# A change to a kernel

A Trainium2 kernel in raw Bass. Each change is traced through the code before it is run; then its result is given, and at the end why.

## The inputs

From the reference program:

~~~python
kernel_name = 'mk_sandwich_d1_jaxref_r4_e4b3e1'
~~~

The reference program's inputs, by name, type and shape:

~~~text
L0_attn_x: float32 [8, 512, 256]
L0_attn_W_qkv: float32 [768, 256]
L0_attn_W_o: float32 [256, 256]
L0_attn_W_LTM: float32 [16, 16, 16]
L0_attn_V_gs: float32 [16]
L0_attn_V_T0: float32 [16]
L0_attn_beta_tau: float32 [16]
L0_attn_beta_gm: float32 [16]
L0_attn_C_ch: float32 [16]
L0_attn_gamma: float32 [16]
L0_attn_alpha_ppd: float32 [1]
L0_attn_IC_threshold: float32 [1]
L0_ffn_W_fc: float32 [1024, 256]
L0_ffn_W_proj: float32 [256, 1024]
~~~

## The kernel

This version passes the check below. Parts that the changes do not touch are left out, as marked.

~~~python
from contextlib import ExitStack
import numpy as np
import concourse.bass as bass
from concourse import mybir
F32 = mybir.dt.float32
F32R = mybir.dt.float32r
BF16 = mybir.dt.bfloat16
ALU = mybir.AluOpType
ACT = mybir.ActivationFunctionType
AX = mybir.AxisListType
B, L, D, H, DK, F = 8, 512, 256, 16, 16, 1024
P = 128
KT = D // P
HALVES = KT
HH = H // HALVES
TILES = L // P
FT = F // P
GRP = 4
SLOTS = 16
HS = SLOTS // HALVES
NS = 4
NZ = 4
NV = 8
NU = 3
LN_EPS = 1e-5
STEPS, BETA, THRESHOLD = 5, 0.9, 1.0
def spike_count(y):
    mem, spikes = np.float32(0), 0
    for _ in range(STEPS):
        reset = np.float32(mem - np.float32(THRESHOLD) > 0)
        mem = np.float32(np.float32(BETA) * mem + y) - reset * np.float32(THRESHOLD)
        spikes += int(mem - np.float32(THRESHOLD) > 0)
    return spikes
def spike_drives():
    out = []
    for k in range(1, STEPS + 1):
        low, high = np.float32(0), np.float32(2)
        while np.nextafter(low, high, dtype=np.float32) < high:
            mid = np.float32((low + high) / 2)
            low, high = (mid, high) if spike_count(mid) < k else (low, mid)
        out.append(float(low))
    return out
DRIVES = spike_drives()
BELOW_ONE = float(np.nextafter(np.float32(1), np.float32(0)))
def step_features(s):
    j = s % HS
    first = j // 2 + 8 * (j % 2)
    return s // HS, (first, first + 4)
def build(nc, x, w_qkv, w_o, w_fc, w_proj, w_ltm, head_params, shared_params, ident, head_mask, pick, out):
    ctx = ExitStack()
    with ctx:
        def sb(name, shape, dt=F32):
            return ctx.enter_context(nc.sbuf_tensor(name, shape, dt))
        def ps(name, shape):
            return ctx.enter_context(nc.psum_tensor(name, shape, F32))
        def sem(name):
            return ctx.enter_context(nc.semaphore(name))
        wqkv_s = sb("wqkv_s", [P, 2, KT, 3 * D], F32R)
        wfc_s = sb("wfc_s", [P, 2, KT, F], F32R)
        wo_sb = sb("wo_sb", [P, HALVES, D])
        wproj_sb = sb("wproj_sb", [P, FT, D])
        ident_sb = sb("ident_sb", [P, P])
        mask_sb = sb("mask_sb", [P, HH])
        mean_sb = sb("mean_sb", [P, HH])
        ones_sb = sb("ones_sb", [P, P])
        osum = sb("osum", [P, HALVES])
        wt = sb("wt", [P, HALVES * DK])
        hp = sb("hp", [P, 6, HALVES])
        shp = sb("shp", [P, 2])
        vn = sb("vn", [P, HALVES * DK])
        absv, zt, goc, marg, signm, sp_v, t0, t1, t2 = (
            sb(name, [P, HALVES * DK]) for name in "absv zt goc marg signm sp_v t0 t1 t2".split())
        gvt = sb("gvt", [P, HALVES])
        rch = sb("rch", [P, HALVES])
        ret = sb("ret", [P, HALVES * DK])
        coef = sb("coef", [P, HALVES * DK])
        wblk = sb("wblk", [P, HALVES, DK, HH])
        summer = sb("summer", [P, HALVES, 4, GRP, 4 * HH])
        eps_sb = sb("eps_sb", [P, 2])
        ksum = sb("ksum", [P, KT, H])
# ... lines 81 to 83 left out
        rdev = [sb(f"rdev{i}", [P, TILES]) for i in range(4)]
        nmr = sb("nmr", [P, TILES])
        squares = {n: sb(f"squares{n}", [P, TILES]) for n in (1, 4)}
        spread = {n: sb(f"spread{n}", [P, TILES]) for n in (1, 4)}
        twice_mean = sb("twice_mean", [P, TILES])
        eight = sb("eight", [P, TILES])
        minus_half = sb("minus_half", [P, TILES])
        xa = sb("xa", [P, TILES, D])
        xf = sb("xf", [P, KT, L])
        xt = sb("xt", [P, 2, KT, L], F32R)
        kc = sb("kc", [P, L])
        ksq = sb("ksq", [P, L])
        kdev = sb("kdev", [P, TILES * HH])
        krd = sb("krd", [P, TILES * HH])
        krx = sb("krx", [P, TILES, DK, HH])
        kf = sb("kf", [P, L])
        qf = sb("qf", [P, HALVES, L])
        vf = sb("vf", [P, HALVES, L])
        vrep = sb("vrep", [P, NV, L])
        v_rows = nc.dram_tensor("v_rows", (2 * HALVES, P, L), F32, kind="Internal").ap()
        state = sb("state", [P, NS, 2, L])
        prod = sb("prod", [P, NZ, 2, L])
        yt = sb("yt", [P, HALVES, L])
        oo = sb("oo", [P, TILES, D])
        x1 = [sb(f"x1_{i}", [P, TILES, D]) for i in range(2)]
        x1f = sb("x1f", [P, KT, L])
        x1t = sb("x1t", [P, 2, KT, L], F32R)
        hr = sb("hr", [P, 2, L])
        ht = sb("ht", [P, FT, L])
        yf = sb("yf", [P, TILES, D])
        spk = sb("spk", [P, TILES, D])
        sign = sb("sign", [P, 2, STEPS, 2, D], BF16)
        drive_sb = sb("drive_sb", [P, STEPS])
        ident_b = sb("ident_b", [P, P], BF16)
        wfc_raw = ht[:, :, :].rearrange("p f l -> p (f l)")[:, 0:KT * F].rearrange("p (t n) -> p t n", t=KT)
        wqkv_raw = state[:, :, :, :].rearrange("p z i l -> p (z i l)")[:, 0:KT * 3 * D].rearrange(
            "p (t n) -> p t n", t=KT)
        p_u = [ps(f"p_u{i}", [P, L]) for i in range(NU)]
        p_k = ps("p_k", [P, L])
        p_y = ps("p_y", [P, L])
        p_a = ps("p_a", [P, L])
        p_c = [ps(f"p_c{i}", [P, L]) for i in range(2)]
        S = {name: sem(name) for name in """
            x_in wv_in wkq_in params_in tables_in weights_in again_in out_done
            setup_ready setup_exp centred wv_high wv_low wk_high wk_low wq_high wq_low wide_high wide_low
            halves_set ones_ready wv_mean wv_centred wkq_mean wkq_centred wide_mean wide_copied wide_centred wo_mean wo_centred tables_done setup_step
            n1_stats n1_var n1_dev n1_step n1_done  xt_turned xt_done xt_high xt_low
            k_proj k_sq k_var k_dev k_rdev k_spread k_scale k_done k_bank  v_proj v_done  q_proj q_done
            v_out hebb_done state_done prod_done sum_done y_done
            o_proj o_done n2_stats n2_var n2_dev n2_step n2_done x1_done
            n3_stats n3_var n3_dev n3_step n3_done  x1_turned x1t_done x1t_high x1t_low
            up_done relu_done h_done down_done yf_done
            sign_done count_done spk_done n4_stats n4_var n4_dev n4_step n4_offset n4_done pool_step res_done""".split()}
        v_in = [sem(f"v_in{i}") for i in range(NV)]
        def at(value):
            return max(value, 0) if isinstance(value, int) else value
        def run(iteration):
            iteration(0, True, False, False, True)
            iteration(1, True, True, False, True)
            iteration(2, True, True, True, True)
            for g in range(3, B - 1):
                iteration(g, True, True, True, True)
            iteration(B - 1, True, True, True, False)
            iteration(B, False, True, True, False)
            iteration(B + 1, False, False, True, False)
        def tokens(u):
            return slice(u * P, (u + 1) * P)
        def heads_inside(a):
            return a.rearrange("(h e) n -> e h n", e=DK)
        def heads_first(w):
            return w.rearrange("p (c h e) -> p c h e", h=HH, e=DK)
        def heads_last(w):
            return w.rearrange("p (c e h) -> p c h e", h=HH, e=DK)
        def by_tile(a, b):
            return a[b * L:(b + 1) * L, :].rearrange("(u p) d -> p u d", p=P)
        PASSES = ((0, 0), (0, 1), (1, 0))
        block = ctx.enter_context(nc.Block())
        @block.sync
        def _(sp):
            w_rows = w_qkv.rearrange("(t p) n -> p t n", p=P)
            sp.dma_start(xa[:, :, :], by_tile(x, 0)).then_inc(S["x_in"], 16)
            sp.dma_start(ident_sb[:, :], ident).then_inc(S["tables_in"], 16)
            sp.dma_start(wqkv_raw[:, :, 2 * D:3 * D], w_rows[:, :, 2 * D:3 * D]).then_inc(S["wv_in"], 16)
            sp.dma_start(wqkv_raw[:, :, 0:2 * D], w_rows[:, :, 0:2 * D]).then_inc(S["wkq_in"], 16)
            sp.dma_start(wfc_raw, w_fc.rearrange("(t p) n -> p t n", p=P)).then_inc(S["weights_in"], 16)
            sp.dma_start(wo_sb[:, :, :], w_o.rearrange("(t p) n -> p t n", p=P)).then_inc(S["weights_in"], 16)
            sp.dma_start(wproj_sb[:, :, :], w_proj.rearrange("(t p) n -> p t n", p=P)).then_inc(S["weights_in"], 16)
            def load_x(b):
                sp.wait_ge(S["xt_turned"], at(KT * b))
                sp.dma_start(xa[:, :, :], by_tile(x, b)).then_inc(S["x_in"], 16)
            def store_v(b, half):
                sp.wait_ge(S["v_done"], at(2 * b + half + 1))
                sp.dma_start(v_rows[(2 * b + half) % 4], vf[:, half, :]).then_inc(S["v_out"], 16)
            def spread_v(b, s):
                half, features = step_features(s)
                if s % HS == 0:
                    sp.wait_ge(S["v_out"], 16 * (2 * b + half + 1))
                for i, d in enumerate(features):
                    n = 2 * (SLOTS * b + s) + i
                    sp.wait_ge(S["hebb_done"], at(n - NV + 1))
                    rows = v_rows[(2 * b + half) % 4, d * HH:(d + 1) * HH, :]
                    sp.dma_start(vrep[:, n % NV, :], rows.unsqueeze(0).broadcast_to([DK, HH, L])).then_inc(
                        v_in[n % NV], 16)
            def store_out(b):
                sp.wait_ge(S["res_done"], at(b + 1))
                sp.dma_start(by_tile(out, b), x1[b % 2][:, :, :]).then_inc(S["out_done"], 16)
            def load_again(b):
                sp.wait_ge(S["out_done"], at(16 * (b - 1)))
                sp.dma_start(x1[b % 2][:, :, :], by_tile(x, b)).then_inc(S["again_in"], 16)
            load_x(1)
            store_v(0, 0)
            for g in range(B):
                for s in range(SLOTS):
                    spread_v(g, s)
                    if s == 4: store_v(g, 1)
# ... lines 199 to 205 left out
            store_out(B - 1)
            sp.wait_ge(S["out_done"], at(16 * B))
        @block.tensor
        def _(pe):
            def turn_x(b, t):
                pe.wait_ge(S["k_done"], at(2 * b))
                pe.wait_ge(S["xt_done"], at(KT * b + t))
                pe.wait_ge(S["n1_done"], at(TILES * (b + 1)))
                for u in range(TILES):
                    last = pe.transpose(p_a[:, tokens(u)], xa[:, u, t * P:(t + 1) * P], ident_sb[:, :])
                last.then_inc(S["xt_turned"], 1)
            def project(b, first_col, done, bank=p_a):
                for t in range(KT):
                    for i, j in PASSES:
                        last = pe.matmul(bank[:, :], wqkv_s[:, i, t, first_col:first_col + P], xt[:, j, t, :],
                                         start=(t == i == j == 0), stop=(t == KT - 1 and i == 1))
                last.then_inc(S[done], 1)
            def project_v(b, half):
                pe.wait_ge(S["xt_low"], at(KT * (b + 1)))
                pe.wait_ge(S["k_done"], at(2 * b + half))
                project(b, 2 * D + half * P, "v_proj")
            def project_k(b, half):
                pe.wait_ge(S["v_done"], at(2 * b + half + 1))
                project(b, D + half * P, "k_proj")
            def project_q(b, half):
                pe.wait_ge(S["k_dev"], at(2 * b + half + 1))
                project(b, half * P, "q_proj")
            def key_variance(b, half):
                pe.wait_ge(S["k_sq"], at(2 * b + half + 1))
                for u in range(TILES):
                    last = pe.matmul(p_a[:, u * HH:(u + 1) * HH], ksq[:, u * P:(u + 1) * P], mean_sb[:, :],
                                     start=True, stop=True)
                last.then_inc(S["k_var"], 1)
            def key_scale(b, half):
                pe.wait_ge(S["k_spread"], at(2 * b + half + 1))
                pe.wait_ge(S["q_done"], at(2 * b + half + 1))
                for u in range(TILES):
                    scale = krx[:, u, :, :].rearrange("p e h -> p (e h)")
                    last = pe.transpose(p_a[:, tokens(u)], scale, ident_sb[:, :])
                last.then_inc(S["k_scale"], 1)
            def sums(b, m):
                half, dl = m // 4, m % 4
                if dl == 0:
                    pe.wait_ge(S["y_done"], at(2 * b + half))
                    pe.wait_ge(S["q_done"], at(2 * b + half + 1))
                    pe.matmul(p_y[:, :], wblk[:, half, :, :].rearrange("p d h -> p (d h)"), qf[:, half, :],
                              start=True, stop=False, skip_group_check=True)
                pe.wait_ge(S["prod_done"], at(SLOTS * b + 2 * m + 2))
                for grp in range(GRP):
                    s = 2 * m + grp // 2
                    last = pe.matmul(p_y[32 * grp:32 * grp + 32, :], summer[:, half, dl, grp, :],
                                     prod[:, s % NZ, grp % 2, :], start=False, stop=(dl == 3),
                                     skip_group_check=True)
                last.then_inc(S["sum_done"], 1)
            def project_out(b, t):
                pe.wait_ge(S["relu_done"], at(FT * b - 1 + t))
                pe.wait_ge(S["y_done"], at(2 * (b + 1)))
                for i in range(2):
                    for half in range(HALVES):
                        last = pe.matmul(p_c[(t + 1) % 2][:, i * D:(i + 1) * D], yt[:, half, tokens(2 * t + i)],
                                         wo_sb[:, half, :], start=(half == 0), stop=(half == HALVES - 1))
                last.then_inc(S["o_proj"], 1)
            def down(b, u, next_too):
                if u == 0: pe.wait_ge(S["h_done"], at(FT * (b + 1)))
                if u < 2 and next_too: pe.wait_ge(S["o_done"], at(2 * (b + 1) + u + 1))
                if u >= 2: pe.wait_ge(S["yf_done"], at(TILES * b + u - 1))
                for f in range(FT):
                    last = pe.matmul(p_c[(u + 1) % 2][:, 0:D], ht[:, f, tokens(u)], wproj_sb[:, f, :],
                                     start=(f == 0), stop=(f == FT - 1))
                last.then_inc(S["down_done"], 1)
            def count_spikes(b, pair):
                pe.wait_ge(S["sign_done"], at(2 * b + pair + 1))
                pe.wait_ge(S["yf_done"], at(TILES * b + 3 + pair))
                for j in range(STEPS):
                    last = pe.matmul(p_c[(pair + 1) % 2][:, :], ident_b[:, :], sign[:, pair, j, :, :],
                                     start=(j == 0), stop=(j == STEPS - 1))
                last.then_inc(S["count_done"], 1)
            def turn_x1(b, t):
                pe.wait_ge(S["n3_done"], at(TILES * (b + 1)))
                pe.wait_ge(S["o_done"], at(2 * (b + 1)))
                pe.wait_ge(S["spk_done"], at(2 * (b - 1) + t + 1))
                for u in range(TILES):
                    last = pe.transpose(p_c[(t + 1) % 2][:, tokens(u)], oo[:, u, t * P:(t + 1) * P], ident_sb[:, :])
                last.then_inc(S["x1_turned"], 1)
            def up(b, f):
                pe.wait_ge(S["x1t_low"], at(KT * (b + 1)))
                pe.wait_ge(S["relu_done"], at(FT * b + f - 1))
                for t in range(KT):
                    for i, j in PASSES:
                        last = pe.matmul(p_c[(f + 1) % 2][:, :], wfc_s[:, i, t, f * P:(f + 1) * P], x1t[:, j, t, :],
                                         start=(t == i == j == 0), stop=(t == KT - 1 and i == 1))
                last.then_inc(S["up_done"], 1)
            def column_means(bank, src, done):
                for t in range(KT):
                    last = pe.matmul(bank, ones_sb[:, :], src[:, t, :], start=(t == 0), stop=(t == KT - 1))
                last.then_inc(S[done], 1)
# ... lines 302 to 319 left out
            pe.wait_ge(S["tables_done"], 1)
            def iteration(g, now, before, two_before, after):
                b, b1, b2 = g + 1, g - 1, g - 2
                for s in range(SLOTS):
                    if g == 0 and s == 1:
                        pe.wait_ge(S["weights_in"], 48)
                        pe.wait_ge(S["v_done"], 1)
                        column_means(p_c[0][:, :], wfc_raw[:, :, 0:L], "wide_mean")
                        column_means(p_c[1][:, :], wfc_raw[:, :, L:F], "wide_mean")
                    if g == 1 and s == 1:
                        pe.wait_ge(S["wo_centred"], 1)
                        pe.wait_ge(S["wide_centred"], 2)
                    if g == 1 and s == 9: pe.wait_ge(S["wide_low"], 4)
                    if before and s in (0, 1): sums(b1, 6 + s)
                    if now and s >= 4 and s % 2 == 0: sums(g, (s - 4) // 2)
                    if now:
                        if s == 0: project_v(g, 1)
                        if s == 1: project_k(g, 1)
                        if s == 2: key_variance(g, 1)
                    if before and s == 2:
                        project_out(b1, 0)
                        project_out(b1, 1)
                    if now and s == 3: project_q(g, 1)
                    if now and s == 5: key_scale(g, 1)
                    if after and s == 6: turn_x(b, 0)
                    if two_before and 3 <= s < 7: down(b2, s - 3, before)
                    if after:
                        if s == 7: turn_x(b, 1)
                        if s == 10: project_v(b, 0)
                        if s == 11: project_k(b, 0)
                        if s == 13: project_q(b, 0)
                        if s == 14: key_scale(b, 0)
                    if two_before and s in (8, 9): count_spikes(b2, s - 8)
                    if before and s == 9:
                        turn_x1(b1, 0)
                        turn_x1(b1, 1)
                    if after and not before and s == 11: key_variance(b, 0)
                    if before:
                        if s == 10: up(b1, 0)
                        if s == 11:
                            up(b1, 1)
                            if after: key_variance(b, 0)
                            up(b1, 2)
                        if s == 13:
                            up(b1, 3)
                            up(b1, 4)
                        if s == 14: up(b1, 5)
                        if s == 15:
                            up(b1, 6)
                            up(b1, 7)
            run(iteration)
        @block.scalar
        def _(act):
# ... lines 373 to 379 left out
            def deviation(n, b):
                act.wait_ge(S[f"n{n}_var"], at(b + 1))
                if n in (1, 4):
                    eps = eps_sb[:, 1:2] if n == 4 else eps_sb[:, 0:1]
                    nc.scalar.activation(dev[n - 1][:, :], squares[n][:, :], ACT.Sqrt, bias=eps, scale=1.0 / D).then_inc(
                        S[f"n{n}_dev"], 1)
                else:
                    nc.scalar.activation(dev[n - 1][:, :], moments[n - 1][:, :, 1], ACT.Sqrt, bias=eps_sb[:, 0:1]).then_inc(
                        S[f"n{n}_dev"], 1)
            def norm(n, b, src, dst, used, count):
                act.wait_ge(S[f"n{n}_step"], at(b + 1))
                act.wait_ge(S[used], at(count))
                for u in range(TILES):
                    nc.scalar.activation(dst[:, u, :], src[:, u, :], ACT.Identity,
                                         scale=rdev[n - 1][:, u:u + 1]).then_inc(S[f"n{n}_done"], 1)
            def norm4(b):
                act.wait_ge(S["n4_offset"], at(b + 1))
                for u in range(TILES):
                    nc.scalar.activation(spk[:, u, :], spk[:, u, :], ACT.Identity, scale=rdev[3][:, u:u + 1],
                                         bias=nmr[:, u:u + 1]).then_inc(S["n4_done"], 1)
            def copy(src, dst, ready, count, done):
                act.wait_ge(S[ready], at(count))
                nc.scalar.copy(dst, src).then_inc(S[done], 1)
            def norm1(b):
                norm(1, b, xa, xa, "x_in", 16 * (b + 1))
            def copy_xt(b, t):
                act.wait_ge(S["xt_low"], at(KT * (b - 1) + t + 1))
                copy(p_a[:, :], xf[:, t, :], "xt_turned", KT * b + t + 1, "xt_done")
                copy(xf[:, t, :], xt[:, 0, t, :], "xt_done", KT * b + t + 1, "xt_high")
            def square_k(b, half):
                act.wait_ge(S["k_proj"], at(2 * b + half + 1))
                act.wait_ge(S["k_done"], at(2 * b + half))
                nc.scalar.copy(kc[:, :], p_a[:, :])
                nc.scalar.activation(ksq[:, :], p_a[:, :], ACT.Square).then_inc(S["k_sq"], 1)
            def key_deviation(b, half):
                act.wait_ge(S["k_var"], at(2 * b + half + 1))
                nc.scalar.activation(kdev[:, :], p_a[:, 0:TILES * HH], ACT.Sqrt, bias=eps_sb[:, 0:1]).then_inc(
                    S["k_dev"], 1)
            def spread_k(b, half):
                act.wait_ge(S["k_rdev"], at(2 * b + half + 1))
                act.wait_ge(S["k_scale"], at(2 * b + half))
                scale = krd[:, :].rearrange("p (u h) -> p u h", h=HH).unsqueeze(2)
                nc.scalar.copy(krx[:, :, :, :], scale.broadcast_to([P, TILES, DK, HH])).then_inc(S["k_spread"], 1)
            def copy_v(b, half):
                act.wait_ge(S["v_out"], at(16 * (2 * (b - 1) + half + 1)))
                copy(p_a[:, :], vf[:, half, :], "v_proj", 2 * b + half + 1, "v_done")
            def copy_key(b, half):
                act.wait_ge(S["hebb_done"], DK * (2 * b + half))
                copy(kf[:, :], p_k[:, :], "k_done", 2 * b + half + 1, "k_bank")
            def copy_q(b, half):
                act.wait_ge(S["prod_done"], at(SLOTS * (b - 1) + HS * (half + 1)))
                copy(p_a[:, :], qf[:, half, :], "q_proj", 2 * b + half + 1, "q_done")
            def copy_y(b, half):
                act.wait_ge(S["o_proj"], at(2 * b))
                copy(p_y[:, :], yt[:, half, :], "sum_done", HS * b + 4 * (half + 1), "y_done")
            def copy_o(b, t):
                act.wait_ge(S["x1_turned"], at(KT * b))
                copy(p_c[(t + 1) % 2][:, :], oo[:, 2 * t:2 * t + 2, :].rearrange("p u d -> p (u d)"), "o_proj",
                     2 * b + t + 1, "o_done")
            def copy_x1t(b, t):
                act.wait_ge(S["x1t_low"], at(KT * (b - 1) + t + 1))
                copy(p_c[(t + 1) % 2][:, :], x1f[:, t, :], "x1_turned", KT * b + t + 1, "x1t_done")
                copy(x1f[:, t, :], x1t[:, 0, t, :], "x1t_done", KT * b + t + 1, "x1t_high")
            def hidden(b, f):
                act.wait_ge(S["up_done"], at(FT * b + f + 1))
                act.wait_ge(S["h_done"], at(FT * b + f - 1))
                nc.scalar.activation(hr[:, f % 2, :], p_c[(f + 1) % 2][:, :], ACT.Relu).then_inc(S["relu_done"], 1)
                act.wait_ge(S["relu_done"], at(FT * b + f + 1))
                nc.scalar.activation(ht[:, f, :], hr[:, f % 2, :], ACT.Square).then_inc(S["h_done"], 1)
            def copy_yf(b, u):
                act.wait_ge(S["sign_done"], at(2 * (b - 1) + u // 2 + 1))
                copy(p_c[(u + 1) % 2][:, 0:D], yf[:, u, :], "down_done", TILES * b + u + 1, "yf_done")
            def signs(b, pair):
                act.wait_ge(S["yf_done"], at(TILES * b + 2 * (pair + 1)))
                act.wait_ge(S["count_done"], at(2 * (b - 1) + pair + 1))
                for j in range(STEPS):
                    last = nc.scalar.activation(sign[:, pair, j, :, :], yf[:, 2 * pair:2 * pair + 2, :], ACT.Sign,
                                                bias=drive_sb[:, j:j + 1], scale=BELOW_ONE)
                last.then_inc(S["sign_done"], 1)
            def copy_count(b, pair):
                act.wait_ge(S["res_done"], at(b))
                copy(p_c[(pair + 1) % 2][:, :], spk[:, 2 * pair:2 * pair + 2, :].rearrange("p u d -> p (u d)"),
                     "count_done", 2 * b + pair + 1, "spk_done")
            def centre_out():
                act.wait_ge(S["wo_mean"], 1)
                for half in range(HALVES):
                    last = nc.scalar.activation(wo_sb[:, half, :], wo_sb[:, half, :], ACT.Identity,
                                                bias=osum[:, half:half + 1])
                last.then_inc(S["wo_centred"], 1)
# ... lines 469 to 471 left out
            act.wait_ge(S["wv_centred"], 1)
            nc.scalar.copy(wqkv_s[:, 0, :, 2 * D:3 * D], wqkv_raw[:, :, 2 * D:3 * D]).then_inc(S["wv_high"], 1)
            copy_xt(0, 0)
            copy_xt(0, 1)
            act.wait_ge(S["wkq_centred"], 1)
            for t in range(KT):
                last = nc.scalar.copy(heads_last(wqkv_s[:, 0, t, D:2 * D]), heads_first(wqkv_raw[:, t, D:2 * D]))
            last.then_inc(S["wk_high"], 1)
            copy(p_c[0][:, :], vf[:, 0, :], "v_proj", 1, "v_done")
            for t in range(KT):
                last = nc.scalar.copy(heads_last(wqkv_s[:, 0, t, 0:D]), heads_first(wqkv_raw[:, t, 0:D]))
            last.then_inc(S["wq_high"], 1)
            act.wait_ge(S["setup_ready"], 2)
            nc.scalar.activation(ret[:, :], goc[:, :], ACT.Exp, scale=-1.0)
            nc.scalar.activation(signm[:, :], marg[:, :], ACT.Tanh).then_inc(S["setup_exp"], 1)
            square_k(0, 0)
            key_deviation(0, 0)
            copy(p_c[1][:, :], qf[:, 0, :], "q_proj", 1, "q_done")
            spread_k(0, 0)
            copy_key(0, 0)
            def iteration(g, now, before, two_before, after):
                b, b1, b2 = g + 1, g - 1, g - 2
                for s in range(SLOTS):
                    if g == 0 and s in (3, 4):
                        copy(p_c[s - 3][:, :], hr[:, s - 3, :], "wide_mean", s - 2, "wide_copied")
                    if g == 0 and s == 9:
                        act.wait_ge(S["wide_centred"], 2)
                        nc.scalar.copy(wfc_s[:, 0, :, :], wfc_raw).then_inc(S["wide_high"], 1)
                    if g == 0 and s == 15: centre_out()
                    if s == 0:
                        if now and before: copy_key(g, 0)
                        if now: copy_v(g, 1)
                        if two_before:
                            hidden(b2, 6)
                            hidden(b2, 7)
                    if s == 1:
                        if now: square_k(g, 1)
                    if s == 2:
                        if after: deviation(1, b)
                        if before: copy_y(b1, 1)
                        if now: key_deviation(g, 1)
                    if s == 3:
                        if before:
                            copy_o(b1, 0)
                            copy_o(b1, 1)
                        if now: copy_q(g, 1)
                        if after: norm1(b)
                    if s == 4:
                        if before: deviation(2, b1)
                        if now: spread_k(g, 1)
                        if two_before: copy_yf(b2, 0)
                    if s == 5:
# ... lines 524 to 532 left out
                    if s == 8:
                        if now: copy_key(g, 1)
                        if after: copy_xt(b, 1)
                        if two_before: copy_yf(b2, 3)
# ... lines 537 to 566 left out
        def _(dve):
            v = nc.vector
            steps = [0]
            def step(ins):
                steps[0] += 1
                ins.then_inc(S["setup_step"], 1)
                dve.wait_ge(S["setup_step"], steps[0])
            def statistics(n, b, src, ready, count):
                dve.wait_ge(S[ready], at(count))
                dve.wait_ge(S[f"n{n}_var"], at(b))
                for u in range(TILES):
                    last = v.bn_stats(stats[n - 1][:, u, :], src[:, u, :])
                last.then_inc(S[f"n{n}_stats"], 1)
            def moments_of(n, b):
                dve.wait_ge(S[f"n{n}_stats"], at(b + 1))
                dve.wait_ge(S[f"n{n}_step"], at(b))
                for u in range(TILES):
                    last = v.bn_aggr(moments[n - 1][:, u, :], stats[n - 1][:, u, :])
                last.then_inc(S[f"n{n}_var"], 1)
            def scales(n, b):
                dve.wait_ge(S[f"n{n}_dev"], at(b + 1))
                dve.wait_ge(S[f"n{n}_done"], at(TILES * b))
                v.reciprocal(rdev[n - 1][:, :], dev[n - 1][:, :]).then_inc(S[f"n{n}_step"], 1)
            def mean_out():
                dve.wait_ge(S["weights_in"], 48)
                step(v.tensor_reduce(osum[:, :], wo_sb[:, :, :], AX.X, ALU.add))
                v.tensor_scalar(osum[:, :], osum[:, :], -1.0 / D, None, ALU.mult).then_inc(S["wo_mean"], 1)
            def key_reciprocal(b, half):
                dve.wait_ge(S["k_dev"], at(2 * b + half + 1))
                dve.wait_ge(S["k_spread"], at(2 * b + half))
                v.reciprocal(krd[:, :], kdev[:, :]).then_inc(S["k_rdev"], 1)
            def norm_k(b, half):
                dve.wait_ge(S["k_scale"], at(2 * b + half + 1))
                dve.wait_ge(S["k_bank"], at(2 * b + half))
                v.tensor_tensor(kf[:, :], p_a[:, :], kc[:, :], ALU.mult).then_inc(S["k_done"], 1)
            def hebbian(b, s, i):
                n = 2 * (SLOTS * b + s) + i
                dve.wait_ge(v_in[n % NV], 16 * (n // NV + 1))
                dve.wait_ge(S["state_done"], at(n - NU + 1))
                if s % HS == 0 and i == 0:
                    dve.wait_ge(S["k_bank"], at(2 * b + s // HS + 1))
                v.tensor_tensor(p_u[n % NU][:, :], vrep[:, n % NV, :], p_k[:, :], ALU.mult).then_inc(
                    S["hebb_done"], 1)
            def scan(b, s, i):
                half, features = step_features(s)
                r = half * DK + features[i]
                n = 2 * (SLOTS * b + s) + i
                dve.wait_ge(S["hebb_done"], n + 1)
                if i == 0:
                    dve.wait_ge(S["prod_done"], at(SLOTS * b + s + 1 - NS))
                v.tensor_tensor_scan(state[:, s % NS, i, :], ret[:, r:r + 1].broadcast_to([P, L]),
                                     p_u[n % NU][:, :], 0.0, ALU.mult, ALU.add).then_inc(S["state_done"], 1)
            v.memset(eps_sb[:, 0:1], LN_EPS)
            v.memset(eps_sb[:, 1:2], LN_EPS * (2 * STEPS) ** 2)
            for j in range(STEPS):
                v.memset(drive_sb[:, j:j + 1], -DRIVES[j])
            v.memset(eight[:, :], 8.0)
            v.memset(minus_half[:, :], -0.5).then_inc(S["halves_set"], 1)
            v.memset(ones_sb[:, :], 1.0 / D).then_inc(S["ones_ready"], 1)
            step(v.memset(summer[:, :, :, :, :], 0.0))
            dve.wait_ge(S["params_in"], 48)
            step(v.tensor_tensor(gvt[:, :], hp[:, 0, :], hp[:, 1, :], ALU.subtract))
            for half in range(HALVES):
                hs = slice(half * DK, (half + 1) * DK)
                last = v.tensor_scalar(vn[:, hs], wt[:, hs], gvt[:, half:half + 1], None, ALU.add)
            step(last)
            step(v.tensor_scalar(absv[:, :], vn[:, :], -1.0, None, ALU.mult))
            v.tensor_tensor(absv[:, :], absv[:, :], vn[:, :], ALU.max).then_inc(S["setup_ready"], 1)
            statistics(1, 0, xa, "x_in", 16)
            moments_of(1, 0)
            scales(1, 0)
            dve.wait_ge(S["setup_exp"], 1)
            step(v.tensor_scalar(t0[:, :], zt[:, :], 2.0, None, ALU.add))
            step(v.reciprocal(t0[:, :], t0[:, :]))
            step(v.tensor_tensor(t0[:, :], t0[:, :], zt[:, :], ALU.mult))
            step(v.tensor_tensor(t1[:, :], t0[:, :], t0[:, :], ALU.mult))
            step(v.tensor_scalar(t2[:, :], t1[:, :], 1.0 / 15, None, ALU.mult))
            dve.wait_ge(S["wv_mean"], 1)
            v.tensor_tensor(wqkv_raw[:, :, 2 * D:3 * D], wqkv_raw[:, :, 2 * D:3 * D],
                            p_u[0][:, 0:D].unsqueeze(1).broadcast_to([P, KT, D]), ALU.subtract).then_inc(
                S["wv_centred"], 1)
            dve.wait_ge(S["tables_in"], 32)
            dve.wait_ge(S["wkq_in"], 16)
            kw = wqkv_raw[:, :, D:2 * D].rearrange("p t (h e) -> p t h e", e=DK)
            for t in range(KT):
                last = v.tensor_reduce(ksum[:, t, :], kw[:, t, :, :], AX.X, ALU.add)
            step(last)
            step(v.tensor_scalar(ksum[:, :, :], ksum[:, :, :], 1.0 / DK, None, ALU.mult))
            for t in range(KT):
                v.tensor_tensor(kw[:, t, :, :], kw[:, t, :, :], ksum[:, t, :].unsqueeze(2).broadcast_to([P, H, DK]),
# ... lines 657 to 664 left out
            step(v.reciprocal(rch[:, :], hp[:, 4, :]))
            dve.wait_ge(S["wkq_mean"], 1)
            v.tensor_tensor(wqkv_raw[:, :, 0:2 * D], wqkv_raw[:, :, 0:2 * D],
                            p_u[1][:, 0:2 * D].unsqueeze(1).broadcast_to([P, KT, 2 * D]), ALU.subtract).then_inc(
                S["wkq_centred"], 1)
            for half in range(HALVES):
# ... lines 671 to 675 left out
            def low_weights(first_col, high, low):
                cols = slice(first_col, first_col + D)
                dve.wait_ge(S[high], 1)
                for t in range(KT):
                    last = v.tensor_tensor(heads_last(wqkv_s[:, 1, t, cols]), heads_first(wqkv_raw[:, t, cols]),
                                           heads_last(wqkv_s[:, 0, t, cols]).bitcast(F32), ALU.subtract)
                last.then_inc(S[low], 1)
# ... lines 683 to 686 left out
            step(v.scalar_tensor_tensor(t2[:, :], vn[:, :], 0.0, zt[:, :], ALU.is_ge, ALU.max))
            step(v.tensor_tensor(t1[:, :], t1[:, :], t2[:, :], ALU.mult))
            dve.wait_ge(S["setup_exp"], 2)
            for half in range(HALVES):
                hs = slice(half * DK, (half + 1) * DK)
                step(v.scalar_tensor_tensor(t0[:, hs], sp_v[:, hs], hp[:, 3, half:half + 1], t1[:, hs], ALU.mult,
                                            ALU.mult))
            for half in range(HALVES):
                hs = slice(half * DK, (half + 1) * DK)
                step(v.scalar_tensor_tensor(coef[:, hs], signm[:, hs], hp[:, 5, half:half + 1], t0[:, hs], ALU.mult,
                                            ALU.mult))
            mask = mask_sb[:, :].unsqueeze(1)
            for half in range(HALVES):
                hs = slice(half * DK, (half + 1) * DK)
                v.tensor_tensor(wblk[:, half, :, :], mask.broadcast_to([P, DK, HH]),
                                wt[:, hs].unsqueeze(2).broadcast_to([P, DK, HH]), ALU.mult)
                for dl in range(4):
                    by_group = coef[:, hs].rearrange("p (g l) -> p g l", g=GRP)[:, :, dl]
                    last = v.tensor_tensor(summer[:, half, dl, :, dl * HH:(dl + 1) * HH],
                                           mask.broadcast_to([P, GRP, HH]),
                                           by_group.unsqueeze(2).broadcast_to([P, GRP, HH]), ALU.mult)
            last.then_inc(S["tables_done"], 1)
            key_reciprocal(0, 0)
            norm_k(0, 0)
            def iteration(g, now, before, two_before, after):
                b, b1, b2 = g + 1, g - 1, g - 2
                for s in range(SLOTS):
                    first = s % HS == 0
                    if now and not first: hebbian(g, s, 0)
                    if s > 0 and now: scan(g, s - 1, 1)
                    if s == 0 and before: scan(b1, SLOTS - 1, 1)
                    if after and s == 0 and g > 0: statistics(1, b, xa, "x_in", 16 * (b + 1))
                    if before and s == 8: scales(3, b1)
                    if now:
                        if first: hebbian(g, s, 0)
                        hebbian(g, s, 1)
                        scan(g, s, 0)
                    if g == 0 and s == 0: statistics(1, b, xa, "x_in", 16 * (b + 1))
                    if after and s == 3: scales(1, b)
                    if now and s == 4: key_reciprocal(g, 1)
                    if before and s == 4:
                        statistics(2, b1, oo, "o_done", 2 * (b1 + 1))
                        moments_of(2, b1)
                    if before and s == 5: scales(2, b1)
                    if now and s == 6: norm_k(g, 1)
                    if before and s == 7:
                        statistics(3, b1, x1[b1 % 2], "x1_done", b1 + 1)
                        moments_of(3, b1)
                    if two_before and s == 10: statistics(4, b2, spk, "spk_done", 2 * (b2 + 1))
                    if two_before and s == 13: scales(4, b2)
                    if g == 0 and s == 13: mean_out()
                    if after and s == 13: key_reciprocal(b, 0)
                    if after and s == 15: norm_k(b, 0)
            run(iteration)
        @block.gpsimd
        def _(pool):
            p = nc.gpsimd
            def read(b, s):
                pool.wait_ge(S["state_done"], at(2 * (SLOTS * b + s + 1)))
                pool.wait_ge(S["sum_done"], at(HS * b + s // 2 - 1))
                if s % HS == 0:
                    pool.wait_ge(S["q_done"], at(2 * b + s // HS + 1))
                p.tensor_tensor(prod[:, s % NZ, :, :], state[:, s % NS, :, :],
                                qf[:, s // HS, :].unsqueeze(1).broadcast_to([P, 2, L]), ALU.mult).then_inc(
                    S["prod_done"], 1)
            def add_attention(b):
                pool.wait_ge(S["n2_done"], at(TILES * (b + 1)))
                pool.wait_ge(S["again_in"], at(16 * (b + 1)))
                p.tensor_tensor(x1[b % 2][:, :, :], x1[b % 2][:, :, :], oo[:, :, :], ALU.add).then_inc(S["x1_done"], 1)
            def add_feed_forward(b):
                pool.wait_ge(S["n4_done"], at(TILES * (b + 1)))
                p.tensor_tensor(x1[b % 2][:, :, :], x1[b % 2][:, :, :], spk[:, :, :], ALU.add).then_inc(S["res_done"], 1)
            def rest(value, high, low, ready, count, done):
                pool.wait_ge(S[ready], at(count))
                p.tensor_tensor(low, value, high.bitcast(F32), ALU.subtract).then_inc(S[done], 1)
            def low_x(b, t):
                rest(xf[:, t, :], xt[:, 0, t, :], xt[:, 1, t, :], "xt_high", KT * b + t + 1, "xt_low")
            def low_x1(b, t):
                rest(x1f[:, t, :], x1t[:, 0, t, :], x1t[:, 1, t, :], "x1t_high", KT * b + t + 1, "x1t_low")
            rest(wqkv_raw[:, :, 2 * D:3 * D], wqkv_s[:, 0, :, 2 * D:3 * D], wqkv_s[:, 1, :, 2 * D:3 * D], "wv_high", 1,
                 "wv_low")
            steps = [0]
            def step(ins):
                steps[0] += 1
                ins.then_inc(S["pool_step"], 1)
                pool.wait_ge(S["pool_step"], steps[0])
            def moments_of(n, b):
                pool.wait_ge(S[f"n{n}_stats"], at(b + 1))
                pool.wait_ge(S[f"n{n}_dev"], at(b))
                means = [stats[n - 1][:, :, i] for i in (1, 4)]
                sums = [stats[n - 1][:, :, i] for i in (2, 5)]
                if n == 4:
                    p.tensor_tensor(twice_mean[:, :], means[0], means[1], ALU.add)
                p.tensor_tensor(squares[n][:, :], sums[0], sums[1], ALU.add)
                step(p.tensor_tensor(spread[n][:, :], means[0], means[1], ALU.subtract))
                step(p.tensor_tensor(spread[n][:, :], spread[n][:, :], eight[:, :], ALU.mult))
                step(p.tensor_tensor(spread[n][:, :], spread[n][:, :], spread[n][:, :], ALU.mult))
                p.tensor_tensor(squares[n][:, :], squares[n][:, :], spread[n][:, :], ALU.add).then_inc(S[f"n{n}_var"], 1)
            def spike_offsets(b):
                pool.wait_ge(S["n4_step"], at(b + 1))
                pool.wait_ge(S["n4_done"], at(TILES * b))
                step(p.tensor_tensor(twice_mean[:, :], twice_mean[:, :], minus_half[:, :], ALU.mult))
                p.tensor_tensor(nmr[:, :], twice_mean[:, :], rdev[3][:, :], ALU.mult).then_inc(S["n4_offset"], 1)
            pool.wait_ge(S["halves_set"], 1)
            low_x(0, 0)
            low_x(0, 1)
            def centre_wide(part):
                cols = slice(part * L, (part + 1) * L)
                pool.wait_ge(S["wide_copied"], part + 1)
                p.tensor_tensor(wfc_raw[:, :, cols], wfc_raw[:, :, cols],
                                hr[:, part, :].unsqueeze(1).broadcast_to([P, KT, L]), ALU.subtract).then_inc(
                    S["wide_centred"], 1)
            def low_wide(t, part):
                cols = slice(part * L, (part + 1) * L)
                rest(wfc_raw[:, t, cols], wfc_s[:, 0, t, cols], wfc_s[:, 1, t, cols], "wide_high", 1, "wide_low")
            def iteration(g, now, before, two_before, after):
                b, b1, b2 = g + 1, g - 1, g - 2
                for s in range(SLOTS):
                    if after and s == 1: moments_of(1, b)
                    if two_before and s == 11: moments_of(4, b2)
                    if two_before and s == 14: spike_offsets(b2)
                    if s > 0 and now: read(g, s - 1)
                    if g == 0 and s in (5, 6): centre_wide(s - 5)
                    if g == 0 and 10 <= s < 14: low_wide((s - 10) // 2, s % 2)
                    if s == 0 and before: read(b1, SLOTS - 1)
                    if before and s == 6: add_attention(b1)
                    if after and s in (7, 9): low_x(b, (s - 7) // 2)
                    if before and s == 10:
                        low_x1(b1, 0)
                        low_x1(b1, 1)
                    if two_before and s == 15: add_feed_forward(b2)
            run(iteration)
def constants():
    ident = np.eye(P, dtype=np.float32)
    head_of = np.arange(P) // DK
    head_mask = (head_of[:, None] == np.arange(HH)[None, :]).astype(np.float32)
    pick = np.zeros((P, DK, P), np.float32)
    for d in range(DK):
        pick[d * HH + head_of, d, np.arange(P)] = 1.0
    return ident, head_mask, pick
def kernel(**inputs):
    import concourse.bacc as _bacc
# ... lines 829 to 831 left out
    def by_value_feature(w):
        return w.reshape(HALVES, HH, DK, -1).transpose(0, 2, 1, 3).reshape(D, -1)
    w_qkv = a["L0_attn_W_qkv"]
    w_qkv = np.concatenate([w_qkv[:2 * D], by_value_feature(w_qkv[2 * D:])]).T
    w_o = by_value_feature(a["L0_attn_W_o"].T)
    w_ltm = a["L0_attn_W_LTM"].reshape(HALVES, HH, DK, DK).transpose(1, 3, 0, 2).reshape(P, HALVES * DK)
    names = ["V_gs", "V_T0", "beta_tau", "beta_gm", "C_ch", "gamma"]
    by_head = np.stack([a["L0_attn_" + n].reshape(HALVES, HH).T for n in names], 1)
    head_params = np.repeat(by_head, DK, 0)
    shared = np.broadcast_to(np.concatenate([a["L0_attn_alpha_ppd"], a["L0_attn_IC_threshold"]])[None], (P, 2))
# ... lines 842 to 849 left out
    for name, value in given.items():
        value = np.ascontiguousarray(value)
        arrays[f"in_{name}"] = value
        args.append(nc.dram_tensor(f"in_{name}", value.shape, _mybir.dt.from_np(value.dtype),
                                   kind="ExternalInput").ap())
    out = nc.dram_tensor("out", (B * L, D), _mybir.dt.float32, kind="ExternalOutput").ap()
# ... lines 856 to 859 left out
~~~

## The check

Each version is built for the chip and then run in the instruction-level simulator with its race detector on. The run must end, and the outputs must be finite and agree with the reference within bounds. A version can fail by a data race, a semaphore race, a deadlock, NaN or inf, wrong values, a read of memory that it has not written, or a refusal by the build. The simulator fills memory that was never written with NaN and refuses most reads of bytes that still belong to an earlier tile. The race detector takes semaphore waits and drains, with what follows from them, as order. Queue order serves between TensorE's matmuls and transposes, except in the row-tile case below; on another engine it does not order a compute instruction's write after an earlier compute instruction's read, whatever the distance. It also counts as data races, when nothing orders them, two engines on one PSUM bank and 32-partition quadrant, reads included; two matmuls from different row tiles of one tiling mode into one bank and quadrant; and two Pool instructions in which different Q7 cores both read or both write the same 16 partitions, the cores being counted from each operand's start partition. A wait on an engine's compute instruction covers its earlier compute instructions. Most reads of SBUF or PSUM bytes last written under another tensor's name are refused, padding included.

## Change 1, to the kernel above

~~~diff
--- before.py
+++ after.py
@@ -46,6 +46,10 @@
     j = s % HS
     first = j // 2 + 8 * (j % 2)
     return s // HS, (first, first + 4)
+def on_pool(n):
+    return n % 8 == 7
+def before_on_vector(n):
+    return n - (n + 1) // 8
 def build(nc, x, w_qkv, w_o, w_fc, w_proj, w_ltm, head_params, shared_params, ident, head_mask, pick, out):
     ctx = ExitStack()
     with ctx:
@@ -96,7 +100,8 @@
         kdev = sb("kdev", [P, TILES * HH])
         krd = sb("krd", [P, TILES * HH])
         krx = sb("krx", [P, TILES, DK, HH])
-        kf = sb("kf", [P, L])
+        kf = sb("kf", [P, HALVES, L])
+        us = sb("us", [P, 2, L])
         qf = sb("qf", [P, HALVES, L])
         vf = sb("vf", [P, HALVES, L])
         vrep = sb("vrep", [P, NV, L])
@@ -129,7 +134,7 @@
             halves_set ones_ready wv_mean wv_centred wkq_mean wkq_centred wide_mean wide_copied wide_centred wo_mean wo_centred tables_done setup_step
             n1_stats n1_var n1_dev n1_step n1_done  xt_turned xt_done xt_high xt_low
             k_proj k_sq k_var k_dev k_rdev k_spread k_scale k_done k_bank  v_proj v_done  q_proj q_done
-            v_out hebb_done state_done prod_done sum_done y_done
+            v_out pool_hebb_done u_moved hebb_done state_done prod_done sum_done y_done
             o_proj o_done n2_stats n2_var n2_dev n2_step n2_done x1_done
             n3_stats n3_var n3_dev n3_step n3_done  x1_turned x1t_done x1t_high x1t_low
             up_done relu_done h_done down_done yf_done
@@ -180,7 +185,10 @@
                     sp.wait_ge(S["v_out"], 16 * (2 * b + half + 1))
                 for i, d in enumerate(features):
                     n = 2 * (SLOTS * b + s) + i
-                    sp.wait_ge(S["hebb_done"], at(n - NV + 1))
+                    if on_pool(n):
+                        sp.wait_ge(S["pool_hebb_done"], at(n // 8 - 1))
+                    else:
+                        sp.wait_ge(S["hebb_done"], at(before_on_vector(n - NV) + 1))
                     rows = v_rows[(2 * b + half) % 4, d * HH:(d + 1) * HH, :]
                     sp.dma_start(vrep[:, n % NV, :], rows.unsqueeze(0).broadcast_to([DK, HH, L])).then_inc(
                         v_in[n % NV], 16)
@@ -424,8 +432,12 @@
                 act.wait_ge(S["v_out"], at(16 * (2 * (b - 1) + half + 1)))
                 copy(p_a[:, :], vf[:, half, :], "v_proj", 2 * b + half + 1, "v_done")
             def copy_key(b, half):
-                act.wait_ge(S["hebb_done"], DK * (2 * b + half))
-                copy(kf[:, :], p_k[:, :], "k_done", 2 * b + half + 1, "k_bank")
+                act.wait_ge(S["hebb_done"], before_on_vector(DK * (2 * b + half)))
+                copy(kf[:, half, :], p_k[:, :], "k_done", 2 * b + half + 1, "k_bank")
+            def move_u(b, s):
+                n = 2 * (SLOTS * b + s) + 1
+                act.wait_ge(S["state_done"], at(n - NU + 1))
+                copy(us[:, n // 8 % 2, :], p_u[n % NU][:, :], "pool_hebb_done", n // 8 + 1, "u_moved")
             def copy_q(b, half):
                 act.wait_ge(S["prod_done"], at(SLOTS * (b - 1) + HS * (half + 1)))
                 copy(p_a[:, :], qf[:, half, :], "q_proj", 2 * b + half + 1, "q_done")
@@ -492,6 +504,7 @@
             def iteration(g, now, before, two_before, after):
                 b, b1, b2 = g + 1, g - 1, g - 2
                 for s in range(SLOTS):
+                    if now and s % 4 == 3: move_u(g, s)
                     if g == 0 and s in (3, 4):
                         copy(p_c[s - 3][:, :], hr[:, s - 3, :], "wide_mean", s - 2, "wide_copied")
                     if g == 0 and s == 9:
@@ -597,8 +610,9 @@
                 v.reciprocal(krd[:, :], kdev[:, :]).then_inc(S["k_rdev"], 1)
             def norm_k(b, half):
                 dve.wait_ge(S["k_scale"], at(2 * b + half + 1))
-                dve.wait_ge(S["k_bank"], at(2 * b + half))
-                v.tensor_tensor(kf[:, :], p_a[:, :], kc[:, :], ALU.mult).then_inc(S["k_done"], 1)
+                dve.wait_ge(S["k_bank"], at(2 * (b - 1) + half + 1))
+                dve.wait_ge(S["pool_hebb_done"], at(HS // 4 * (2 * (b - 1) + half + 1)))
+                v.tensor_tensor(kf[:, half, :], p_a[:, :], kc[:, :], ALU.mult).then_inc(S["k_done"], 1)
             def hebbian(b, s, i):
                 n = 2 * (SLOTS * b + s) + i
                 dve.wait_ge(v_in[n % NV], 16 * (n // NV + 1))
@@ -611,7 +625,10 @@
                 half, features = step_features(s)
                 r = half * DK + features[i]
                 n = 2 * (SLOTS * b + s) + i
-                dve.wait_ge(S["hebb_done"], n + 1)
+                if on_pool(n):
+                    dve.wait_ge(S["u_moved"], n // 8 + 1)
+                else:
+                    dve.wait_ge(S["hebb_done"], before_on_vector(n) + 1)
                 if i == 0:
                     dve.wait_ge(S["prod_done"], at(SLOTS * b + s + 1 - NS))
                 v.tensor_tensor_scan(state[:, s % NS, i, :], ret[:, r:r + 1].broadcast_to([P, L]),
@@ -719,7 +736,7 @@
                     if before and s == 8: scales(3, b1)
                     if now:
                         if first: hebbian(g, s, 0)
-                        hebbian(g, s, 1)
+                        if s % 4 != 3: hebbian(g, s, 1)
                         scan(g, s, 0)
                     if g == 0 and s == 0: statistics(1, b, xa, "x_in", 16 * (b + 1))
                     if after and s == 3: scales(1, b)
@@ -749,6 +766,14 @@
                 p.tensor_tensor(prod[:, s % NZ, :, :], state[:, s % NS, :, :],
                                 qf[:, s // HS, :].unsqueeze(1).broadcast_to([P, 2, L]), ALU.mult).then_inc(
                     S["prod_done"], 1)
+            def pool_hebbian(b, s):
+                half = s // HS
+                n = 2 * (SLOTS * b + s) + 1
+                pool.wait_ge(v_in[n % NV], 16 * (n // NV + 1))
+                pool.wait_ge(S["k_done"], at(2 * b + half + 1))
+                pool.wait_ge(S["u_moved"], at(n // 8 - 1))
+                p.tensor_tensor(us[:, n // 8 % 2, :], vrep[:, n % NV, :], kf[:, half, :], ALU.mult).then_inc(
+                    S["pool_hebb_done"], 1)
             def add_attention(b):
                 pool.wait_ge(S["n2_done"], at(TILES * (b + 1)))
                 pool.wait_ge(S["again_in"], at(16 * (b + 1)))
@@ -809,6 +834,7 @@
                     if g == 0 and s in (5, 6): centre_wide(s - 5)
                     if g == 0 and 10 <= s < 14: low_wide((s - 10) // 2, s % 2)
                     if s == 0 and before: read(b1, SLOTS - 1)
+                    if now and s % 4 == 2: pool_hebbian(g, s + 1)
                     if before and s == 6: add_attention(b1)
                     if after and s in (7, 9): low_x(b, (s - 7) // 2)
                     if before and s == 10:
~~~

### Trace

1. The hunks, in order.
- `on_pool(n)` is true for n % 8 == 7. `before_on_vector(n)` is n − (n+1)//8.
- `kf` grows from [P, L] to [P, HALVES, L]; `us` [P, 2, L] is new. That is 6 KiB per partition in all.
- Semaphores `pool_hebb_done` and `u_moved` are new.
- `spread_v`: the wait before refilling `vrep[:, n % NV, :]` is split between `pool_hebb_done` and `hebb_done`.
- `copy_key`: the `hebb_done` count is rescaled and its source becomes `kf[:, half, :]`. `move_u` is new on ScalarE: `us` to `p_u[n % NU]`.
- ScalarE iteration: `move_u(g, s)` at s % 4 == 3.
- `norm_k`: new waits, and it writes `kf[:, half, :]`.
- `scan`: waits for `u_moved` or the rescaled `hebb_done`.
- DVE iteration: `hebbian(g, s, 1)` is skipped at s % 4 == 3.
- `pool_hebbian` is new on Pool, called at s % 4 == 2 for s+1.

2. Counting. Pool takes n = 7, 15, 23, 31, which is s = 3, 7, 11, 15 with i = 1. This matches n = 2(16b+s)+1 and the skipped DVE calls. For a vector n, (n+1)//8 equals n//8, so the DVE count after n is before(n)+1: n = 6 gives 7, and n = 8 gives 7+1 = 8. `copy_key` at 16 waits for 14, the vector products of one half. For n = 0 in `spread_v`, before(−8)+1 = −8+1+1 = −6, clamped to 0; for n = 6, before(−2)+1 = 0. The vector counts hold.

3. Is `us` reused safely? `pool.wait_ge(S["u_moved"], at(n // 8 - 1))`: with k = n//8, the slot is k % 2 and its previous user is k−2, whose move makes `u_moved` k−1. For n = 23, k = 2, the wait is for 1, which is the move of n = 7. The two slots justify the "− 1". The first read of `us` by `move_u` follows `pool_hebb_done` ≥ k+1, so the bytes are written by then.

4. Is `vrep` reused safely? For Pool products n % NV is always 7, so there is one slot and its previous user is k−1. After product k−1 completes, `pool_hebb_done` is k. The line is `sp.wait_ge(S["pool_hebb_done"], at(n // 8 - 1))`, which waits for k−1.
- n = 7: k = 0, clamped to 0; slot fresh.
- n = 15: k = 1, waits for 0. The reader n = 7 would give 1. Nothing is waited for.
- n = 23: k = 2, waits for 1 (n = 7), while the last reader is n = 15, count 2.
- n = 255 (last): k = 31, waits for 30; 31 is needed.
The wait is one product short at every refill.

5. Does some other wait cover it? Just before n = 15, the sync queue handles n = 14, waiting for `hebb_done` ≥ before(6)+1 = 7, which is DVE product 6. Product 6 waited for `state_done` ≥ 6−3+1 = 4, scans 0 to 3. None of these needs Pool product 7: on DVE only scan 7 waits for `u_moved` ≥ 1, and the first DVE product whose own `state_done` wait needs scan 7 is n = 10. So product 6 can be done with Pool product 7 not started. `store_v(0, 1)` at s = 4 waits for `v_done` ≥ 2, set by ScalarE at s = 0, before any `move_u`.

Lines 199 to 205 of the sync loop are left out, so a wait there could cover one refill. A per-trip cover cannot be read from the printed code.

For n = 23 the neighbour n = 22 waits for product 14, which needed `state_done` ≥ 12, thus scan 7 and Pool product 7, but not Pool product 15. The gap repeats.

6. What collides at n = 15? The refill DMA writes `vrep[:, 7, :]` while Pool's `us = vrep[:, 7, :] * kf` for n = 7 may still read it. Pool reaches that product after `read(0, 1)`, which itself needs `state_done` ≥ 4, the same condition that lets DVE product 6 go. The refill and Pool's read can therefore be close in time. The race detector goes by ordering waits, and none exists here. The refill is also unordered with the earlier DMA for n = 7: only Pool waits for that one's `v_in[7]`, and the Trainium skill's DMA page says that two DMAs through one engine are not ordered in their writes. The shared `v_in[7]` is exposed too: increments of both DMAs could meet Pool's wait for 16. That is a semaphore fault with the same cause.

7. `kf`. `norm_k(b, half)` waits for `k_bank` ≥ 2(b−1)+half+1, the previous `copy_key` from that half, and for `pool_hebb_done` ≥ 2(2(b−1)+half+1). Two Pool products belong to each half: for b = 1, half 0, it waits for 2, the products 7 and 15. Both readers of the old `kf` are covered. Pool reads after `k_done` ≥ 2b+half+1. This one is closed.

8. `p_u`. `move_u` for n = 7 writes `p_u[1]` after `state_done` ≥ 5, so scan 4, the bank's last reader, is done. Scan 7 waits for `u_moved` ≥ 1, and DVE product 10 in that bank waits for `state_done` ≥ 8. No two engines share the bank unordered. Pool touches only `us`, `vrep` and `kf`, all SBUF, so its lack of PSUM access is respected.

9. Deadlock. Pool at s = 2 runs `read(g, 1)`, then product 7; ScalarE at s = 3 moves it; DVE reaches scan 7 at s = 4. Pool product 7 needs `v_in[7]` and `k_done` only. At s = 6 Pool product 15 comes before `add_attention`, so it does not depend on that normalisation. ScalarE's work before s = 3 needs products of PE and DVE issued at s ≤ 2. No cycle appears in the printed lines; some ScalarE lines are left out.

10. Space. Summing the main printed tensors gives roughly 199 KiB per partition with the growth, against about 208 KiB usable. Lines 81 to 83 are left out, so an exact total cannot be formed; no refusal follows from what is printed.

11. Weighing. The refill of `vrep` slot 7 is one count short on every trip, and no printed wait replaces it. It is certain as an ordering gap, first met at n = 15. The data race between the DMA write and Pool's read (and the earlier DMA's write) is the main forecast; a semaphore race on `v_in[7]` is the nearest alternative. The other new accesses close.

Verdict before the run: it fails with a data race (chance of passing: 6 in 100).

### Result

The version failed with a data race.

~~~text
RaceCondition: Single-core race (core 0)
WRITE(vrep) without proper synchronization with prior op READ(vrep) which is Pool instruction #16, but this WRITE is only synchronized with Pool instructions through #8. The current op is SDMA packets on HWDGE queue of SP (qSPDynamicHW) engines 0,1,2,3,4,5,6,7,8,9,10,11,12,13,14,15 (#25 on engine 0).
Prior Instruction I-6283 :  PL TensorTensor wait:S[u_moved]>=0 out=[dt.float32@us_set:[[1024, 128], [1, 512]]] in=[dt.float32@vrep_set+3584:[[4096, 128], [1, 512]], dt.float32@kf_set:[[1024, 128], [1, 512]]] op=AluOpType.mult  update:S[pool_hebb_done]++1
Current Instruction I-97 :  SP DMACopy wait:S[pool_hebb_done]>=0 out=[dt.float32@vrep_set+3584:[[4096, 128], [1, 1], [1, 512]]] in=[dt.float32@v_rows_set+61440:[[0, 16], [512, 8], [1, 512]]] queue=qSPDynamicHW mode=Copy oob_is_err=True cce_op=AluOpType.bypass single_packet=False ant_dge_precooked=False  update:S[v_in7]+=16
~~~

## Trying a fix

Steps 4 and 6 found this: offset 3584 is `vrep` slot 7, and 61440 is row 120 of `v_rows`, so I-97 refills it for n = 15 with `pool_hebb_done` >= 0 while I-6283 reads it for n = 7. The count must be `n // 8`.

~~~diff
--- before.py
+++ after.py
@@ -187,5 +187,5 @@
                     n = 2 * (SLOTS * b + s) + i
                     if on_pool(n):
-                        sp.wait_ge(S["pool_hebb_done"], at(n // 8 - 1))
+                        sp.wait_ge(S["pool_hebb_done"], at(n // 8))
                     else:
                         sp.wait_ge(S["hebb_done"], at(before_on_vector(n - NV) + 1))
~~~

Refill k now follows Pool product k - 1, the last reader of slot 7; that product waited for the earlier DMA, so both writes and the `v_in[7]` increments are ordered too. The sync queue waits sooner for Pool: for n = 15 it needs only product 7, which rests on loads already issued. The left-out sync and ScalarE lines leave a small deadlock risk. The other new counts, for `us`, `kf` and `p_u`, close, so a hidden second fault is unlikely. Chance of passing: 91 in 100.

The patched version passed the check.

The run confirms that `n // 8` closes the reported race and that neither a deadlock nor a second fault follows in this check; the patched version was not run on a chip. It cures the fault: each refill of slot 7 waits for that slot's last reader. Only the unsafe early refill is given up, and the move to Pool stays whole. The forecast's deadlock risk rested on left-out lines. The printed code shows no other place to mend.

## Why change 1 failed

The deciding rule comes from the code's own ring: a refill must wait for the count that the slot's last reader leaves. Before the change, `hebb_done` ≥ n − NV + 1 gave that, which is 8 for n = 15, when all products ran on DVE. The Trainium skill's overview says that engines are unsynchronised and order only through semaphores, so a chip could let the DMA overwrite `vrep` during the multiply. Harm on a chip is not run.

The trace in hindsight. Step 4 decided it. Step 9 is false where it says ScalarE's early work "needs products of PE and DVE issued at s ≤ 2": `deviation(1, b)` at s = 2 waits for `n1_var`, which Pool's `moments_of(1, b)` increments at s = 1, and `copy_v` waits for the sync queue's `v_out`. No cycle follows from that.

Step 6's second fault, two DMAs on `v_in[7]`, is gone in the patched version: a refill starts only after the product that waited for the earlier DMA. Step 5 left open lines 199 to 205; the result shows that they do not cover n = 15. Steps 9 and 10 rested partly on left-out lines; the patched version settles deadlock and space for this check.

To carry over. When part of a ring's consumers moves to another engine with its own counter, recompute each refill's wait from the last reader of that slot: with one `vrep` slot shared by all Pool products, the refill for product k needs count k, while the two-slot `us` needs only k − 1.
